# A change to a kernel

A Trainium2 kernel in Tile for eight cores. Each change is traced through the code before it is run; then its result is given, and at the end why.

## The inputs

From the reference program:

~~~python
kernel_name = 'mk_xattn_ffn_d1_seqx_r4_3d6867'
~~~

The reference program's inputs, by name, type and shape, before any split over the cores:

~~~text
x: bfloat16 [8, 512, 256]
ctx_1024: bfloat16 [8, 512, 256]
L0_xattn_w_sim: bfloat16 [768]
L0_xattn_b_sim: bfloat16 [1]
L0_xattn_W_qv: bfloat16 [1024, 256]
L0_xattn_b_qv: bfloat16 [256]
L0_ffn_ln_g: bfloat16 [256]
L0_ffn_ln_b: bfloat16 [256]
L0_ffn_Wq: bfloat16 [256, 1024]
L0_ffn_Wk: bfloat16 [256, 1024]
L0_ffn_Wv: bfloat16 [256, 1024]
L0_ffn_q_scale: bfloat16 [16, 1, 64]
L0_ffn_k_scale: bfloat16 [16, 1, 64]
L0_ffn_Wo: bfloat16 [1024, 256]
L0_ffn_gate_w: bfloat16 [256, 8]
L0_ffn_gate_b: bfloat16 [8]
L0_ffn_w1: bfloat16 [8, 256, 1024]
L0_ffn_b1: bfloat16 [8, 1024]
L0_ffn_w2: bfloat16 [8, 1024, 256]
L0_ffn_b2: bfloat16 [8, 256]
~~~

## The kernel

This version passes the check below.

~~~python
from contextlib import ExitStack
from concourse import bass, mybir
BF = mybir.dt.bfloat16
F32 = mybir.dt.float32
I32 = mybir.dt.int32
ALU = mybir.AluOpType
ACT = mybir.ActivationFunctionType
AX = mybir.AxisListType
B, S, D = 8, 512, 256
NT = S // 128
H, DH = 16, 64
NP = H // 2
E, FF = 8, 1024
NF = FF // 128
EPS = 1e-5
L2EPS = 1e-12
QK = 10.0
SAFE_LOGIT = 60.0
CHUNKS = ((0, 3), (3, 1))
def input_shard_spec():
    ax = ("core_a", "core_b", "hbm")
    return {"x": (ax, None, None), "ctx_1024": (ax, None, None)}
def kernel(tc, ins, outs):
    nc = tc.nc
    out = outs[0]
    V, A, G, T = nc.vector, nc.scalar, nc.gpsimd, nc.tensor
    with (
        tc.sbuf_pool(name="const", bufs=1) as cp,
        tc.sbuf_pool(name="work", bufs=2) as wp,
        ExitStack() as es,
    ):
        ps = es.enter_context(tc.psum_pool(name="ps", bufs=4))
        A.preload_act_table_set("natural_log_exp_and_others")
        x_sb = cp.tile([128, NT, D], BF, name="x_sb")
        ctx_sb = cp.tile([128, NT, D], BF, name="ctx_sb")
        nc.sync.dma_start(out=x_sb[:], in_=ins["x"][0].rearrange("(i p) d -> p i d", p=128))
        nc.scalar.dma_start(out=ctx_sb[:], in_=ins["ctx_1024"][0].rearrange("(i p) d -> p i d", p=128))
        rows = cp.tile([10, 128], BF, name="rows")
        nc.sync.dma_start(out=rows[4:10, :], in_=ins["L0_xattn_w_sim"].rearrange("(a c) -> a c", c=128))
        nc.sync.dma_start(out=rows[0:2, :], in_=ins["L0_ffn_ln_g"].rearrange("(a c) -> a c", c=128))
        nc.sync.dma_start(out=rows[2:4, :], in_=ins["L0_ffn_ln_b"].rearrange("(a c) -> a c", c=128))
        def bcast(name, key, n, eng=None):
            t = cp.tile([128, n], BF, name=name)
            (eng or nc.sync).dma_start(out=t[:], in_=ins[key][:].partition_broadcast(128))
            return t
        wqv = cp.tile([128, 8, D], BF, name="wqv")
        nc.sync.dma_start(out=wqv[:], in_=ins["L0_xattn_W_qv"].rearrange("(k p) d -> p k d", p=128))
        bqv_b = bcast("bqv_b", "L0_xattn_b_qv", D)
        bsim_b = bcast("bsim_b", "L0_xattn_b_sim", 1)
        qkrow = cp.tile([1, 2, H * DH], BF, name="qkrow")
        nc.sync.dma_start(out=qkrow[:, 0, :], in_=ins["L0_ffn_q_scale"].rearrange("h o d -> o (h d)"))
        nc.sync.dma_start(out=qkrow[:, 1, :], in_=ins["L0_ffn_k_scale"].rearrange("h o d -> o (h d)"))
        watt = wp.tile([128, 8192], BF, name="watt", tag="watt", bufs=1)
        def wview(o, k, n):
            return watt[:, o:o + k * n].rearrange("p (k n) -> p k n", k=k)
        wq, wk, wv, wo = wview(0, 2, 1024), wview(2048, 2, 1024), wview(4096, 2, 1024), wview(6144, NP, D)
        for w, key in ((wq, "Wq"), (wk, "Wk")):
            nc.sync.dma_start(out=w, in_=ins["L0_ffn_" + key].rearrange("(k p) d -> p k d", p=128))
        esel = cp.tile([128, 4, 2, DH], BF, name="esel")
        for c in range(4):
            key = "L0_ffn_k_scale" if c % 2 else "L0_ffn_q_scale"
            nc.sync.dma_start(out=esel[32 * c:32 * c + 32, :, :, :].rearrange("p u j d -> p u (j d)"),
                              in_=ins[key].rearrange("(u x j) o d -> x u (o j d)", u=4, x=2)[c // 2].partition_broadcast(32))
        for w, key in ((wv, "Wv"), (wo, "Wo")):
            nc.sync.dma_start(out=w, in_=ins["L0_ffn_" + key].rearrange("(k p) d -> p k d", p=128))
        gw = cp.tile([128, 2, E], BF, name="gw")
        nc.sync.dma_start(out=gw[:], in_=ins["L0_ffn_gate_w"].rearrange("(k p) e -> p k e", p=128))
        gb_b = bcast("gb_b", "L0_ffn_gate_b", E)
        lnb_b = bcast("lnb_b", "L0_ffn_ln_b", D)
        rowsb = cp.tile([64, 128], BF, name="rowsb")
        nc.sync.dma_start(out=rowsb[:], in_=ins["L0_ffn_b1"].rearrange("e (a c) -> (e a) c", c=128))
        b2 = cp.tile([E, D], BF, name="b2")
        nc.sync.dma_start(out=b2[:], in_=ins["L0_ffn_b2"][:])
        w1s, w2s = [], []
        for e in range(E):
            w1 = cp.tile([128, 2, FF], BF, name=f"w1_{e}")
            nc.sync.dma_start(out=w1[:], in_=ins["L0_ffn_w1"][e].rearrange("(k p) f -> p k f", p=128))
            w2 = cp.tile([128, NF, D], BF, name=f"w2_{e}")
            nc.sync.dma_start(out=w2[:], in_=ins["L0_ffn_w2"][e].rearrange("(k p) d -> p k d", p=128))
            w1s.append(w1)
            w2s.append(w2)
        lng_b = bcast("lng_b", "L0_ffn_ln_g", D)
        ident = cp.tile([128, 128], BF, name="ident")
        G.memset(ident[:], 0.0)
        G.affine_select(out=ident[:], in_=ident[:], compare_op=ALU.not_equal, fill=1.0, base=0,
                        pattern=[[-1, 128]], channel_multiplier=1)
        ones_f = cp.tile([128, 128], F32, name="ones_f")
        V.memset(ones_f[:], 1.0)
        identf = cp.tile([128, 128], F32, name="identf")
        G.tensor_copy(identf[:], ident[:])
        bsel = cp.tile([128, 4, 32], BF, name="bsel")
        V.memset(bsel[:], 0.0)
        for u in range(4):
            V.memset(bsel[0:64, u, 2 * u:2 * u + 1], 1.0)
            V.memset(bsel[64:128, u, 2 * u + 1:2 * u + 2], 1.0)
        epsln = cp.tile([128, 3], F32, name="epsln")
        V.memset(epsln[:, 0:1], EPS)
        V.memset(epsln[:, 1:2], EPS * EPS)
        V.memset(epsln[:, 2:3], L2EPS)
        mhalf = cp.tile([128, 1], F32, name="mhalf")
        V.memset(mhalf[:], -0.5)
        def pst(shape, dt, tag="s", bufs=4):
            return ps.tile(shape, dt, name=tag, tag=tag, bufs=bufs)
        def big():
            return pst([128, 1024], F32, "big", 2)
        def sm():
            return pst([128, 512], F32, "s", 4)
        def smb():
            return pst([128, 2, 512], BF, "s", 4)
        def rsqrt(o, i, which, mul=1.0):
            p, n = i.shape[0], i.shape[-1]
            t = wp.tile([128, n], F32, name="lnt", tag=f"lnt{n}", bufs=2)
            A.activation(t[0:p, :], i, ACT.Ln, bias=epsln[0:p, which:which + 1], scale=mul)
            A.activation(o, t[0:p, :], ACT.Exp, scale=-0.5)
        def stats(src, mv):
            st = wp.tile([128, 6], F32, name="bnst", tag="bnst", bufs=4)
            V.bn_stats(out=st[:], in_=src)
            V.bn_aggr(out=mv, in_=st[:])
        def tl(i):
            return slice(i * 128, (i + 1) * 128)
        mv0 = cp.tile([128, NT, 2], F32, name="mv0")
        rs0 = cp.tile([128, NT], F32, name="rs0")
        enc = cp.tile([128, NT, D], BF, name="enc")
        for i2 in range(2):
            for i in (2 * i2, 2 * i2 + 1):
                stats(x_sb[:, i, :], mv0[:, i, :])
            rsqrt(rs0[:, 2 * i2:2 * i2 + 2], mv0[:, 2 * i2:2 * i2 + 2, 1], 0)
        for i in range(NT):
            V.tensor_scalar(out=enc[:, i, :], in0=x_sb[:, i, :], scalar1=mv0[:, i, 0:1], scalar2=rs0[:, i:i + 1],
                            op0=ALU.subtract, op1=ALU.mult)
        xb = wp.tile([128, NT, D], F32, name="xb", tag="xb", bufs=1)
        for i in range(NT):
            G.tensor_tensor(out=xb[:, i, :], in0=x_sb[:, i, :], in1=bqv_b[:], op=ALU.add)
        colp = pst([128, 10], BF)
        T.transpose(colp[:], rows[:], ident[0:10, 0:10])
        cols = cp.tile([128, 10], F32, name="cols")
        V.tensor_copy(cols[:], colp[:])
        w1b = cp.tile([128, 2], BF, name="w1b")
        V.tensor_copy(w1b[:], cols[:, 4:6])
        ctxT = cp.tile([128, 2, S], BF, name="ctxT")
        encT = cp.tile([128, 2, S], BF, name="encT")
        encw = cp.tile([128, 2, S], BF, name="encw")
        p = smb()
        for i in range(NT):
            for dt in range(2):
                T.transpose(p[:, dt, tl(i)], ctx_sb[:, i, tl(dt)], ident[:])
        A.copy(ctxT[:], p[:])
        p = smb()
        for i in range(NT):
            for dt in range(2):
                T.transpose(p[:, dt, tl(i)], enc[:, i, tl(dt)], ident[:])
        V.tensor_scalar(out=encw[:, 0, :], in0=p[:, 0, :], scalar1=cols[:, 8:9], scalar2=cols[:, 6:7],
                        op0=ALU.mult, op1=ALU.add)
        A.activation(encw[:, 1, :], p[:, 1, :], ACT.Identity, bias=cols[:, 7:8], scale=cols[:, 9:10])
        A.copy(encT[:], p[:])
        nmax = cp.tile([128, NT], F32, name="nmax")
        asum = cp.tile([128, NT], F32, name="asum")
        arec = cp.tile([128, NT], F32, name="arec")
        anat = wp.tile([128, 2, NT, S], BF, name="anat", tag="b8", bufs=1)
        An, AT = anat[:, 0], anat[:, 1]
        hqT = cp.tile([128, 2, S], BF, name="hqT")
        ehT = cp.tile([128, 2, S], BF, name="ehT")
        for i in range(NT):
            p = sm()
            for dt in range(2):
                T.matmul(p[:], encw[:, dt, tl(i)], ctxT[:, dt, :], start=dt == 0, stop=dt == 1)
            V.tensor_reduce(out=nmax[:, i:i + 1], in_=p[:], axis=AX.X, op=ALU.max, negate=True)
            a = wp.tile([128, S], BF, name="a_un", tag="a_un", bufs=4)
            A.activation(a[:], p[:], ACT.Exp, bias=nmax[:, i:i + 1], accum_out=asum[:, i:i + 1])
            V.reciprocal(arec[:, i:i + 1], asum[:, i:i + 1])
            V.tensor_scalar(out=An[:, i, :], in0=a[:], scalar1=arec[:, i:i + 1], scalar2=None, op0=ALU.mult)
        bl = sm()
        for i in range(NT):
            for dt in range(2):
                T.matmul(bl[:, i:i + 1], encT[:, dt, tl(i)], w1b[:, dt:dt + 1], start=dt == 0, stop=dt == 1)
        L = cp.tile([128, NT], F32, name="L")
        lmax = cp.tile([128, 1], F32, name="lmax")
        V.scalar_tensor_tensor(out=L[:], in0=bl[:, 0:NT], scalar=bsim_b[:], in1=nmax[:], op0=ALU.add, op1=ALU.subtract)
        V.tensor_reduce(out=lmax[:], in_=L[:], axis=AX.X, op=ALU.max)
        def attn_T(i):
            p = smb()
            for jt in range(NT):
                T.transpose(p[:, 0, tl(jt)], An[:, i, tl(jt)], ident[:])
            dst = AT[:, :, tl(i)]
            src = p[:, 0, :].rearrange("p (a b) -> p a b", a=NT)
            if i % 2:
                V.tensor_copy(dst, src)
            else:
                A.copy(dst, src)
        def hq(i):
            p = sm()
            for dt in range(2):
                for jt in range(NT):
                    T.matmul(p[:, tl(dt)], ctx_sb[:, jt, tl(dt)], AT[:, jt, tl(i)], start=jt == 0, stop=jt == NT - 1)
            pv = p[:, 0:256].rearrange("p (a b) -> p a b", a=2)
            A.copy(hqT[:, :, tl(i)], pv)
            V.tensor_tensor(out=ehT[:, :, tl(i)], in0=pv, in1=encT[:, :, tl(i)], op=ALU.mult)
        attn_T(0)
        attn_T(1)
        p = sm()
        T.transpose(p[0:1, 0:128], lmax[:], identf[:])
        gmax = cp.tile([1, 1], F32, name="gmax")
        V.tensor_reduce(out=gmax[:], in_=p[0:1, 0:128], axis=AX.X, op=ALU.max, negate=True)
        attn_T(2)
        hq(0)
        p = sm()
        T.matmul(p[:, 0:1], ones_f[0:1, :], gmax[:], start=True, stop=True)
        ngm = cp.tile([128, 1], F32, name="ngm")
        V.tensor_copy(ngm[:], p[:, 0:1])
        bp = cp.tile([128, NT], BF, name="bp")
        bsum = cp.tile([128, 1], F32, name="bsum")
        A.activation(bp[:], L[:], ACT.Exp, bias=ngm[:], accum_out=bsum[:])
        attn_T(3)
        hq(1)
        p = sm()
        T.matmul(p[:, 4:5], ones_f[:], bsum[:], start=True, stop=True)
        brec = cp.tile([128, 1], F32, name="brec")
        V.reciprocal(brec[:], p[:, 4:5])
        for dt in range(2):
            for i in range(NT):
                T.matmul(p[:, dt:dt + 1], enc[:, i, tl(dt)], bp[:, i:i + 1], start=i == 0, stop=i == NT - 1)
        hc = cp.tile([128, 2], F32, name="hc")
        V.tensor_scalar(out=hc[:], in0=p[:, 0:2], scalar1=brec[:], scalar2=None, op0=ALU.mult)
        w14 = cp.tile([128, 2, D], BF, name="w14")
        for dt in range(2):
            V.scalar_tensor_tensor(out=w14[:, dt, :], in0=wqv[:, 6 + dt, :], scalar=hc[:, dt:dt + 1], in1=wqv[:, dt, :],
                                   op0=ALU.mult, op1=ALU.add)
        hq(2)
        hq(3)
        x1 = cp.tile([128, NT, D], F32, name="x1")
        mv1 = cp.tile([128, NT, 2], F32, name="mv1")
        rs1 = cp.tile([128, NT], F32, name="rs1")
        hT = cp.tile([128, 2, S], BF, name="hT")
        def to_hT(src, mv, rs, i, dst, which, mul):
            rsqrt(rs[:, i:i + 1], mv[:, i, 1:2], which, mul)
            xh = wp.tile([128, D], BF, name="xh", tag="xh", bufs=3)
            V.tensor_scalar(out=xh[:], in0=src, scalar1=mv[:, i, 0:1], scalar2=rs[:, i:i + 1],
                            op0=ALU.subtract, op1=ALU.mult)
            p = smb()
            for dt in range(2):
                T.transpose(p[:, dt, 0:128], xh[:, tl(dt)], ident[:])
            V.tensor_scalar(out=dst[:, 0, tl(i)], in0=p[:, 0, 0:128], scalar1=cols[:, 0:1], scalar2=cols[:, 2:3],
                            op0=ALU.mult, op1=ALU.add)
            A.activation(dst[:, 1, tl(i)], p[:, 1, 0:128], ACT.Identity, bias=cols[:, 3:4], scale=cols[:, 1:2])
        for i in range(NT):
            p = sm()
            n = 0
            for src, w, o in ((hqT, wqv, 2), (ehT, wqv, 4), (encT, w14, 0)):
                for dt in range(2):
                    T.matmul(p[:, 0:D], src[:, dt, tl(i)], w[:, o + dt, :], start=n == 0, stop=n == 5)
                    n += 1
            V.tensor_tensor(out=x1[:, i, :], in0=p[:, 0:D], in1=xb[:, i, :], op=ALU.add)
            stats(x1[:, i, :], mv1[:, i, :])
            to_hT(x1[:, i, :], mv1, rs1, i, hT, 1, 1.0 + EPS)
        x1b = wp.tile([128, NT, D], F32, name="x1b", tag="xb", bufs=1)
        for i in range(NT):
            G.tensor_tensor(out=x1b[:, i, :], in0=x1[:, i, :], in1=lnb_b[:], op=ALU.add)
        for c in range(4):
            sl = slice(32 * c, 32 * c + 32)
            ev = esel[sl].rearrange("p u j d -> p (u j) d")
            G.tensor_tensor(out=ev, in0=ev, in1=ident[sl, 32 * c:32 * c + 8].unsqueeze(2).to_broadcast([32, 8, DH]),
                            op=ALU.mult)
        b1p = pst([128, 64], BF)
        T.transpose(b1p[:], rowsb[:], ident[0:64, 0:64])
        b1c = cp.tile([128, 64], F32, name="b1c")
        V.tensor_copy(b1c[:], b1p[:])
        raw = [wp.tile([128, NP, S], BF, name="raw", tag="hid", bufs=2) for _ in range(2)]
        rb = [cp.tile([128, S], BF, name=f"rb{h}") for h in range(2)]
        v_sb = cp.tile([128, NT, H, DH + 1], BF, name="v_sb")
        V.memset(v_sb[:, :, :, DH:DH + 1], 1.0)
        oT = wp.tile([128, NP, S], BF, name="oT", tag="b8", bufs=1)
        o_sb = wp.tile([128, NP, NT, 2, DH], BF, name="o_sb", tag="osb", bufs=1)
        o_slots = o_sb[:].rearrange("p a b c d -> p (a b c) d")
        state = {}
        def project_tile(half, k):
            pr, n = 4 * half + k // 2, k % 2
            if k == 0:
                state["n2"] = sm()
            t = 2 * pr + n
            c, u = t % 4, t // 4
            p = sm()
            for dt in range(2):
                T.matmul(p[:], (wq, wk)[n][:, dt, tl(pr)], hT[:, dt, :], start=dt == 0, stop=dt == 1)
            rw = raw[n][:, pr, :]
            if half and n:
                V.tensor_copy(rw, p[:])
            else:
                A.copy(rw, p[:])
            sq = wp.tile([128, S], BF, name="sq", tag="sq", bufs=4)
            (G if (n and half) else V).tensor_tensor(out=sq[:], in0=rw, in1=rw, op=ALU.mult)
            T.matmul(state["n2"][32 * c:32 * c + 32, :], bsel[:, u, :], sq[:], start=u % 2 == 0, stop=u % 2 == 1,
                     tile_position=(0, 32 * c), skip_group_check=True)
            if k == 7:
                rsqrt(rb[half][:], state["n2"][:], 2)
        def project_v(k):
            i, half = divmod(k, 2)
            p = sm()
            for dt in range(2):
                T.matmul(p[:], hT[:, dt, tl(i)], wv[:, dt, half * 512:(half + 1) * 512], start=dt == 0, stop=dt == 1)
            dst = v_sb[:, i, half * 8:half * 8 + 8, 0:DH]
            src = p[:].rearrange("p (h d) -> p h d", d=DH)
            if half:
                A.copy(dst, src)
            else:
                V.tensor_copy(dst, src)
        def normalize(pr):
            res = []
            for n in range(2):
                t = 2 * pr + n
                c, u = t % 4, t // 4
                sl = slice(32 * c, 32 * c + 32)
                p = sm()
                T.matmul(p[:], esel[sl, u, :, :].rearrange("r a b -> r (a b)"), rb[pr // 4][sl, :], start=True, stop=True,
                         tile_position=(32 * c, 0))
                o = wp.tile([128, S], BF, name="qn", tag=f"qn{n}", bufs=3)
                V.tensor_tensor(out=o[:], in0=p[:], in1=raw[n][:, pr, :], op=ALU.mult)
                res.append(o)
            return res
        def scores(dst, qn, kn, hh, kt):
            rows_ = slice(hh * 64, hh * 64 + 64)
            T.matmul(dst, kn[rows_, tl(kt)], qn[rows_, kt * 128:S], start=True, stop=True, tile_position=(hh * 64, 0))
        def mask(view):
            G.affine_select(out=view, in_=view, compare_op=ALU.is_ge, fill=0.0, base=0,
                            pattern=[[0, 2], [1, 128]], channel_multiplier=-1)
        UNITS = {"A": ((0, 0),), "B": ((1, 0), (3, 384)), "C": ((2, 0),)}
        WIDTH = {"A": 512, "B": 512, "C": 256}
        def score_unit(pr, unit, qn, kn):
            w = WIDTH[unit]
            p = big()
            for kt, o in UNITS[unit]:
                for hh in range(2):
                    scores(p[:, hh * 512 + o:hh * 512 + o + 512 - kt * 128], qn, kn, hh, kt)
            P = wp.tile([128, 2, w], BF, name="P" + unit, tag="P" + unit, bufs=2)
            A.activation(P[:], p[:].rearrange("p (a b) -> p a b", a=2)[:, :, 0:w], ACT.Exp, scale=QK)
            for kt, o in UNITS[unit]:
                mask(P[:, :, o:o + 128])
                state[pr, kt] = (P, o)
        def av(pr, qt):
            for hh in range(2):
                slot = (pr * NT + qt) * 2 + hh
                if slot % 7 == 0:
                    state["po"] = sm()
                k = slot % 7
                dst = state["po"][:, k * 65:k * 65 + 65]
                for kt in range(qt + 1):
                    P, o = state[pr, kt]
                    T.matmul(dst, P[:, hh, o + (qt - kt) * 128:o + (qt - kt + 1) * 128], v_sb[:, kt, 2 * pr + hh, :],
                             start=kt == 0, stop=kt == qt)
                if k == 6 or slot == NP * NT * 2 - 1:
                    m = k + 1
                    pv = state["po"][:, 0:m * 65].rearrange("p (k c) -> p k c", c=65)
                    rec = wp.tile([128, 7, 1], F32, name="rec", tag="rec", bufs=3)
                    V.reciprocal(rec[:, 0:m, :], pv[:, :, DH:DH + 1])
                    V.tensor_tensor(out=o_slots[:, slot - k:slot + 1, :], in0=pv[:, :, 0:DH],
                                    in1=rec[:, 0:m, :].to_broadcast([128, m, DH]), op=ALU.mult)
        def transpose_o(pr2):
            p = smb()
            for j in range(2):
                for qt in range(NT):
                    T.transpose(p[:, j, tl(qt)], o_sb[:, 2 * pr2 + j, qt, :, :].rearrange("p a b -> p (a b)"), ident[:])
            if pr2 % 2:
                A.copy(oT[:, 2 * pr2:2 * pr2 + 2, :], p[:])
            else:
                V.tensor_copy(oT[:, 2 * pr2:2 * pr2 + 2, :], p[:])
        for k in range(8):
            project_tile(0, k)
        for k in range(8):
            project_v(k)
        qk = {0: normalize(0), 1: normalize(1)}
        todo = list(range(8))
        for pr in range(NP):
            for unit in "ABC":
                score_unit(pr, unit, *qk[pr])
                if pr:
                    for qt in {"A": (0, 1), "B": (2,), "C": (3,)}[unit]:
                        av(pr - 1, qt)
                if todo:
                    project_tile(1, todo.pop(0))
            if pr + 2 < NP:
                qk[pr + 2] = normalize(pr + 2)
            if pr in (3, 5, 7):
                transpose_o((pr - 3) // 2)
        for qt in range(NT):
            av(NP - 1, qt)
        transpose_o(3)
        mv2 = cp.tile([128, NT, 2], F32, name="mv2")
        rs2 = cp.tile([128, NT], F32, name="rs2")
        h2T = cp.tile([128, 2, S], BF, name="h2T")
        pw = [sm(), sm()]
        for pr in range(NP):
            for i in range(NT):
                T.matmul(pw[i // 2][:, (i % 2) * D:(i % 2 + 1) * D], oT[:, pr, tl(i)], wo[:, pr, :],
                         start=pr == 0 and i % 2 == 0, stop=pr == NP - 1, skip_group_check=True)
        for i in range(NT):
            src = pw[i // 2][:, (i % 2) * D:(i % 2 + 1) * D]
            stats(src, mv2[:, i, :])
            to_hT(src, mv2, rs2, i, h2T, 0, 1.0)
        pg = sm()
        pgv = pg[:, 0:NT * E].rearrange("p (i e) -> p i e", e=E)
        for i in range(NT):
            for dt in range(2):
                T.matmul(pgv[:, i, :], h2T[:, dt, tl(i)], gw[:, dt, :], start=dt == 0, stop=dt == 1)
        gl = cp.tile([128, NT, E], F32, name="gl")
        V.tensor_tensor(out=gl[:], in0=pgv, in1=gb_b[:].unsqueeze(1).to_broadcast([128, NT, E]), op=ALU.add)
        gm = cp.tile([128, NT], F32, name="gm")
        V.tensor_reduce(out=gm[:], in_=gl[:], axis=AX.X, op=ALU.max)
        V.tensor_tensor(out=gl[:], in0=gl[:], in1=gm[:].unsqueeze(2).to_broadcast([128, NT, E]), op=ALU.subtract)
        A.activation(gl[:], gl[:], ACT.Exp)
        gs = cp.tile([128, NT], F32, name="gs")
        V.tensor_reduce(out=gs[:], in_=gl[:], axis=AX.X, op=ALU.add)
        V.reciprocal(gs[:], gs[:])
        gate = cp.tile([128, NT, E], F32, name="gate")
        V.tensor_tensor(out=gate[:], in0=gl[:], in1=gs[:].unsqueeze(2).to_broadcast([128, NT, E]), op=ALU.mult)
        gateb = cp.tile([128, NT, E], BF, name="gateb")
        V.tensor_copy(gateb[:], gate[:])
        acc = cp.tile([128, NT, D], F32, name="acc")
        es.close()
        ps2 = es.enter_context(tc.psum_pool(name="ps2", bufs=1, reuse_waits="tile"))
        def sm2():
            return ps2.tile([128, 512], F32, name="y", tag="y", bufs=3)
        def first_layer(t0, nt, e):
            n = nt * 128
            hid = wp.tile([128, NF, n], BF, name="hid", tag="hid", bufs=2)
            per = 512 // n
            for f in range(NF):
                if f % per == 0:
                    p = ps2.tile([128, 512], F32, name="h", tag="h", bufs=5)
                o = (f % per) * n
                for dt in range(2):
                    T.matmul(p[:, o:o + n], w1s[e][:, dt, tl(f)], h2T[:, dt, t0 * 128:t0 * 128 + n],
                             start=dt == 0, stop=dt == 1)
                if f % per == per - 1:
                    for g in range(f - per + 1, f + 1):
                        o, c = (g % per) * n, e * NF + g
                        A.activation(hid[:, g, :], p[:, o:o + n], ACT.Gelu_apprx_tanh, bias=b1c[:, c:c + 1])
            return hid
        def second_layer(t0, nt, e, hid):
            for i in range(nt):
                p = sm2()
                for f in range(NF):
                    T.matmul(p[:, 0:D], hid[:, f, tl(i)], w2s[e][:, f, :], start=f == 0, stop=f == NF - 1)
                V.scalar_tensor_tensor(out=acc[:, t0 + i, :], in0=p[:, 0:D], scalar=gate[:, t0 + i, e:e + 1],
                                       in1=acc[:, t0 + i, :], op0=ALU.mult, op1=ALU.add)
        def b2_term():
            p = ps2.tile([128, 2, 512], BF, name="y", tag="y", bufs=3)
            for i in range(NT):
                T.transpose(p[0:E, 0, tl(i)], gateb[:, i, :], ident[:])
            gT = cp.tile([E, S], BF, name="gT")
            V.tensor_copy(gT[:], p[0:E, 0, :])
            for i2 in range(2):
                p = sm2()
                for j in range(2):
                    T.matmul(p[:, j * D:(j + 1) * D], gT[:, tl(2 * i2 + j)], b2[:], start=True, stop=True)
                V.tensor_copy(acc[:, 2 * i2:2 * i2 + 2, :], p[:].rearrange("p (a b) -> p a b", a=2))
        mv3 = cp.tile([128, NT, 2], F32, name="mv3")
        rs3 = cp.tile([128, NT], F32, name="rs3")
        mine = cp.tile([128, NT, D], BF, name="mine")
        def finish(c):
            t0, nt = CHUNKS[c]
            for i in range(t0, t0 + nt):
                stats(acc[:, i, :], mv3[:, i, :])
                ve = wp.tile([128, 1], F32, name="ve", tag="ve", bufs=4)
                V.tensor_scalar(out=ve[:], in0=mv3[:, i, 1:2], scalar1=EPS, scalar2=None, op0=ALU.add)
                G.tensor_tensor(out=rs3[:, i:i + 1], in0=ve[:], in1=mhalf[:], op=ALU.pow)
                t = wp.tile([128, D], F32, name="lt", tag="lt", bufs=2)
                V.scalar_tensor_tensor(out=t[:], in0=acc[:, i, :], scalar=mv3[:, i, 0:1], in1=lng_b[:],
                                       op0=ALU.subtract, op1=ALU.mult)
                V.scalar_tensor_tensor(out=mine[:, i, :], in0=t[:], scalar=rs3[:, i:i + 1], in1=x1b[:, i, :],
                                       op0=ALU.mult, op1=ALU.add)
            every = wp.tile([128, 8, nt * D], BF, name="every", tag=("watt", "b8")[c], bufs=1)
            with tc.collective(replica_groups=[list(range(8))], shared_outs=[every[:]], sems=1) as cc:
                (recv,) = cc.sems
                cc.remote_dma_broadcast_einops(every[:], mine[:, t0:t0 + nt, :].rearrange("p i d -> p (i d)"),
                                               remote_sem=recv, repeat="R p f -> S p R f")
                cc.wait_inc(recv, 16, acquire=[every[:]])
            for r0 in range(0, 8, 4):
                eng = nc.sync if r0 else nc.scalar
                for i in range(nt):
                    eng.dma_start(out=out[r0:r0 + 4, tl(t0 + i), :].rearrange("r p d -> p r d"),
                                  in_=every[:, r0:r0 + 4, i * D:(i + 1) * D])
        stages = [(c, e) for c in range(len(CHUNKS)) for e in range(E)]
        hids = {stages[0]: first_layer(*CHUNKS[0], 0)}
        b2_term()
        for k, (c, e) in enumerate(stages):
            if k + 1 < len(stages):
                c2, e2 = stages[k + 1]
                hids[c2, e2] = first_layer(*CHUNKS[c2], e2)
            second_layer(*CHUNKS[c], e, hids[c, e])
            if e == E - 1:
                finish(c)
~~~

## The check

Each version is built for the chip and then run in the instruction-level simulator with its race detector on. The run must end, and the outputs must be finite and agree with the reference within bounds. A version can fail by a data race, a semaphore race, a deadlock, NaN or inf, wrong values, a read of memory that it has not written, or a refusal by the build. The simulator fills memory that was never written with NaN and refuses most reads of bytes that still belong to an earlier tile. Tile gives a tile its slot at its first write; tiles of one tag take their slots in the order in which the code first writes them, while other ready work may be reordered; a deadlock over slots is found when the kernel is built.

## Change 1, to the kernel above

~~~diff
--- before.py
+++ after.py
@@ -88,25 +88,24 @@
         V.memset(ones_f[:], 1.0)
         identf = cp.tile([128, 128], F32, name="identf")
         G.tensor_copy(identf[:], ident[:])
-        bsel = cp.tile([128, 4, 32], BF, name="bsel")
+        bsel = cp.tile([128, 32], BF, name="bsel")
         V.memset(bsel[:], 0.0)
-        for u in range(4):
-            V.memset(bsel[0:64, u, 2 * u:2 * u + 1], 1.0)
-            V.memset(bsel[64:128, u, 2 * u + 1:2 * u + 2], 1.0)
+        V.memset(bsel[0:64, 0:1], 1.0)
+        V.memset(bsel[64:128, 1:2], 1.0)
+        mean_w = cp.tile([128, 128], BF, name="mean_w")
+        V.memset(mean_w[:], 1.0 / D)
         epsln = cp.tile([128, 3], F32, name="epsln")
         V.memset(epsln[:, 0:1], EPS)
         V.memset(epsln[:, 1:2], EPS * EPS)
         V.memset(epsln[:, 2:3], L2EPS)
         mhalf = cp.tile([128, 1], F32, name="mhalf")
         V.memset(mhalf[:], -0.5)
-        def pst(shape, dt, tag="s", bufs=4):
-            return ps.tile(shape, dt, name=tag, tag=tag, bufs=bufs)
-        def big():
-            return pst([128, 1024], F32, "big", 2)
-        def sm():
-            return pst([128, 512], F32, "s", 4)
-        def smb():
-            return pst([128, 2, 512], BF, "s", 4)
+        def pst(shape, dt, tag):
+            return ps.tile(shape, dt, name=tag, tag=tag, bufs={"sc": 4, "s": 2, "n2": 1, "po": 1}[tag])
+        def sm(tag="sc"):
+            return pst([128, 512], F32, tag)
+        def smb(tag="s"):
+            return pst([128, 2, 512], BF, tag)
         def rsqrt(o, i, which, mul=1.0):
             p, n = i.shape[0], i.shape[-1]
             t = wp.tile([128, n], F32, name="lnt", tag=f"lnt{n}", bufs=2)
@@ -131,7 +130,7 @@
         xb = wp.tile([128, NT, D], F32, name="xb", tag="xb", bufs=1)
         for i in range(NT):
             G.tensor_tensor(out=xb[:, i, :], in0=x_sb[:, i, :], in1=bqv_b[:], op=ALU.add)
-        colp = pst([128, 10], BF)
+        colp = pst([128, 10], BF, "s")
         T.transpose(colp[:], rows[:], ident[0:10, 0:10])
         cols = cp.tile([128, 10], F32, name="cols")
         V.tensor_copy(cols[:], colp[:])
@@ -255,46 +254,58 @@
         x1b = wp.tile([128, NT, D], F32, name="x1b", tag="xb", bufs=1)
         for i in range(NT):
             G.tensor_tensor(out=x1b[:, i, :], in0=x1[:, i, :], in1=lnb_b[:], op=ALU.add)
+        jsel = cp.tile([128, 2], BF, name="jsel")
         for c in range(4):
             sl = slice(32 * c, 32 * c + 32)
-            ev = esel[sl].rearrange("p u j d -> p (u j) d")
-            G.tensor_tensor(out=ev, in0=ev, in1=ident[sl, 32 * c:32 * c + 8].unsqueeze(2).to_broadcast([32, 8, DH]),
-                            op=ALU.mult)
-        b1p = pst([128, 64], BF)
+            G.tensor_copy(jsel[sl, :], ident[sl, 32 * c:32 * c + 2])
+        for u in range(4):
+            G.tensor_tensor(out=esel[:, u, :, :], in0=esel[:, u, :, :],
+                            in1=jsel[:].unsqueeze(2).to_broadcast([128, 2, DH]), op=ALU.mult)
+        wsum = cp.tile([128, NP], F32, name="wsum")
+        woc = cp.tile([128, NP, D], BF, name="woc")
+        V.tensor_reduce(out=wsum[:], in_=wo, axis=AX.X, op=ALU.add)
+        G.tensor_scalar(out=wsum[:], in0=wsum[:], scalar1=1.0 / D, scalar2=None, op0=ALU.mult)
+        for pr in range(NP):
+            G.tensor_tensor(out=woc[:, pr, :], in0=wo[:, pr, :], in1=wsum[:, pr:pr + 1].to_broadcast([128, D]),
+                            op=ALU.subtract)
+        b1p = pst([128, 64], BF, "s")
         T.transpose(b1p[:], rowsb[:], ident[0:64, 0:64])
         b1c = cp.tile([128, 64], F32, name="b1c")
         V.tensor_copy(b1c[:], b1p[:])
         raw = [wp.tile([128, NP, S], BF, name="raw", tag="hid", bufs=2) for _ in range(2)]
-        rb = [cp.tile([128, S], BF, name=f"rb{h}") for h in range(2)]
         v_sb = cp.tile([128, NT, H, DH + 1], BF, name="v_sb")
         V.memset(v_sb[:, :, :, DH:DH + 1], 1.0)
         oT = wp.tile([128, NP, S], BF, name="oT", tag="b8", bufs=1)
         o_sb = wp.tile([128, NP, NT, 2, DH], BF, name="o_sb", tag="osb", bufs=1)
-        o_slots = o_sb[:].rearrange("p a b c d -> p (a b c) d")
-        state = {}
-        def project_tile(half, k):
-            pr, n = 4 * half + k // 2, k % 2
-            if k == 0:
-                state["n2"] = sm()
-            t = 2 * pr + n
-            c, u = t % 4, t // 4
-            p = sm()
+        sqs, rbs, qk, prob = {}, {}, {}, {}
+        def project(pr, n, tag="s"):
+            p = sm(tag)
             for dt in range(2):
                 T.matmul(p[:], (wq, wk)[n][:, dt, tl(pr)], hT[:, dt, :], start=dt == 0, stop=dt == 1)
+            return p
+        def square(pr, n, p, early):
             rw = raw[n][:, pr, :]
-            if half and n:
+            sq = wp.tile([128, S], BF, name="sq", tag="sq", bufs=4)
+            if n:
                 V.tensor_copy(rw, p[:])
+                if early:
+                    A.square(sq[:], p[:])
+                else:
+                    G.tensor_tensor(out=sq[:], in0=rw, in1=rw, op=ALU.mult)
             else:
                 A.copy(rw, p[:])
-            sq = wp.tile([128, S], BF, name="sq", tag="sq", bufs=4)
-            (G if (n and half) else V).tensor_tensor(out=sq[:], in0=rw, in1=rw, op=ALU.mult)
-            T.matmul(state["n2"][32 * c:32 * c + 32, :], bsel[:, u, :], sq[:], start=u % 2 == 0, stop=u % 2 == 1,
-                     tile_position=(0, 32 * c), skip_group_check=True)
-            if k == 7:
-                rsqrt(rb[half][:], state["n2"][:], 2)
-        def project_v(k):
+                V.tensor_tensor(out=sq[:], in0=rw, in1=rw, op=ALU.mult)
+            sqs[pr, n] = sq
+        def norms(g):
+            n2 = sm("n2")
+            for c in range(4):
+                T.matmul(n2[32 * c:32 * c + 32, :], bsel[:], sqs[2 * g + c // 2, c % 2][:], start=True, stop=True,
+                         tile_position=(0, 32 * c), skip_group_check=True)
+            rbs[g] = wp.tile([128, S], BF, name="rb", tag="rb", bufs=2)
+            rsqrt(rbs[g][:], n2[:], 2)
+        def project_v(k, tag="s"):
             i, half = divmod(k, 2)
-            p = sm()
+            p = sm(tag)
             for dt in range(2):
                 T.matmul(p[:], hT[:, dt, tl(i)], wv[:, dt, half * 512:(half + 1) * 512], start=dt == 0, stop=dt == 1)
             dst = v_sb[:, i, half * 8:half * 8 + 8, 0:DH]
@@ -303,98 +314,149 @@
                 A.copy(dst, src)
             else:
                 V.tensor_copy(dst, src)
-        def normalize(pr):
-            res = []
+        def normalize(pr, tag="s"):
+            res, pp = [], []
             for n in range(2):
-                t = 2 * pr + n
-                c, u = t % 4, t // 4
+                c = 2 * (pr % 2) + n
                 sl = slice(32 * c, 32 * c + 32)
-                p = sm()
-                T.matmul(p[:], esel[sl, u, :, :].rearrange("r a b -> r (a b)"), rb[pr // 4][sl, :], start=True, stop=True,
-                         tile_position=(32 * c, 0))
+                p = sm(tag)
+                T.matmul(p[:], esel[sl, pr // 2, :, :].rearrange("r a b -> r (a b)"), rbs[pr // 2][sl, :],
+                         start=True, stop=True, tile_position=(32 * c, 0))
+                pp.append(p)
+            for n in range(2):
                 o = wp.tile([128, S], BF, name="qn", tag=f"qn{n}", bufs=3)
-                V.tensor_tensor(out=o[:], in0=p[:], in1=raw[n][:, pr, :], op=ALU.mult)
+                V.tensor_tensor(out=o[:], in0=pp[n][:], in1=raw[n][:, pr, :], op=ALU.mult)
                 res.append(o)
-            return res
-        def scores(dst, qn, kn, hh, kt):
-            rows_ = slice(hh * 64, hh * 64 + 64)
-            T.matmul(dst, kn[rows_, tl(kt)], qn[rows_, kt * 128:S], start=True, stop=True, tile_position=(hh * 64, 0))
-        def mask(view):
-            G.affine_select(out=view, in_=view, compare_op=ALU.is_ge, fill=0.0, base=0,
-                            pattern=[[0, 2], [1, 128]], channel_multiplier=-1)
+            qk[pr] = res
         UNITS = {"A": ((0, 0),), "B": ((1, 0), (3, 384)), "C": ((2, 0),)}
         WIDTH = {"A": 512, "B": 512, "C": 256}
-        def score_unit(pr, unit, qn, kn):
+        def score_unit(pr, unit):
             w = WIDTH[unit]
-            p = big()
+            qn, kn = qk[pr]
+            pp = [sm(), sm()]
             for kt, o in UNITS[unit]:
                 for hh in range(2):
-                    scores(p[:, hh * 512 + o:hh * 512 + o + 512 - kt * 128], qn, kn, hh, kt)
+                    rows_ = slice(hh * 64, hh * 64 + 64)
+                    T.matmul(pp[hh][:, o:o + 512 - kt * 128], kn[rows_, tl(kt)], qn[rows_, kt * 128:S],
+                             start=True, stop=True, tile_position=(hh * 64, 0))
             P = wp.tile([128, 2, w], BF, name="P" + unit, tag="P" + unit, bufs=2)
-            A.activation(P[:], p[:].rearrange("p (a b) -> p a b", a=2)[:, :, 0:w], ACT.Exp, scale=QK)
+            for hh in range(2):
+                A.activation(P[:, hh, :], pp[hh][:, 0:w], ACT.Exp, scale=QK)
             for kt, o in UNITS[unit]:
-                mask(P[:, :, o:o + 128])
-                state[pr, kt] = (P, o)
-        def av(pr, qt):
-            for hh in range(2):
-                slot = (pr * NT + qt) * 2 + hh
-                if slot % 7 == 0:
-                    state["po"] = sm()
-                k = slot % 7
-                dst = state["po"][:, k * 65:k * 65 + 65]
+                view = P[:, :, o:o + 128]
+                G.affine_select(out=view, in_=view, compare_op=ALU.is_ge, fill=0.0, base=0,
+                                pattern=[[0, 2], [1, 128]], channel_multiplier=-1)
+                prob[pr, kt] = (P, o)
+        def av(pr, q2):
+            po = sm("po")
+            for j in range(4):
+                qt, hh = 2 * q2 + j // 2, j % 2
                 for kt in range(qt + 1):
-                    P, o = state[pr, kt]
-                    T.matmul(dst, P[:, hh, o + (qt - kt) * 128:o + (qt - kt + 1) * 128], v_sb[:, kt, 2 * pr + hh, :],
-                             start=kt == 0, stop=kt == qt)
-                if k == 6 or slot == NP * NT * 2 - 1:
-                    m = k + 1
-                    pv = state["po"][:, 0:m * 65].rearrange("p (k c) -> p k c", c=65)
-                    rec = wp.tile([128, 7, 1], F32, name="rec", tag="rec", bufs=3)
-                    V.reciprocal(rec[:, 0:m, :], pv[:, :, DH:DH + 1])
-                    V.tensor_tensor(out=o_slots[:, slot - k:slot + 1, :], in0=pv[:, :, 0:DH],
-                                    in1=rec[:, 0:m, :].to_broadcast([128, m, DH]), op=ALU.mult)
-        def transpose_o(pr2):
+                    P, o = prob[pr, kt]
+                    T.matmul(po[:, j * 65:j * 65 + 65], P[:, hh, o + (qt - kt) * 128:o + (qt - kt + 1) * 128],
+                             v_sb[:, kt, 2 * pr + hh, :], start=kt == 0, stop=kt == qt)
+            pv = po[:, 0:260].rearrange("p (k c) -> p k c", c=65)
+            rec = wp.tile([128, 4, 1], F32, name="rec", tag="rec", bufs=3)
+            V.reciprocal(rec[:], pv[:, :, DH:DH + 1])
+            V.tensor_tensor(out=o_sb[:, pr, 2 * q2:2 * q2 + 2, :, :].rearrange("p a b c -> p (a b) c"), in0=pv[:, :, 0:DH],
+                            in1=rec[:].to_broadcast([128, 4, DH]), op=ALU.mult)
+        def transpose_o(pr):
             p = smb()
-            for j in range(2):
-                for qt in range(NT):
-                    T.transpose(p[:, j, tl(qt)], o_sb[:, 2 * pr2 + j, qt, :, :].rearrange("p a b -> p (a b)"), ident[:])
-            if pr2 % 2:
-                A.copy(oT[:, 2 * pr2:2 * pr2 + 2, :], p[:])
+            for qt in range(NT):
+                T.transpose(p[:, 0, tl(qt)], o_sb[:, pr, qt, :, :].rearrange("p a b -> p (a b)"), ident[:])
+            if pr == NP - 1:
+                V.tensor_copy(oT[:, pr, 0:256], p[:, 0, 0:256])
+                A.copy(oT[:, pr, 256:512], p[:, 0, 256:512])
+            elif pr % 2:
+                A.copy(oT[:, pr, :], p[:, 0, :])
             else:
-                V.tensor_copy(oT[:, 2 * pr2:2 * pr2 + 2, :], p[:])
-        for k in range(8):
-            project_tile(0, k)
-        for k in range(8):
-            project_v(k)
-        qk = {0: normalize(0), 1: normalize(1)}
-        todo = list(range(8))
-        for pr in range(NP):
-            for unit in "ABC":
-                score_unit(pr, unit, *qk[pr])
+                V.tensor_copy(oT[:, pr, :], p[:, 0, :])
+        yT = [None, None]
+        def out_proj(pr, dt):
+            if pr == 0:
+                yT[dt] = sm(("n2", "s")[dt])
+            T.matmul(yT[dt][:], woc[:, pr, tl(dt)], oT[:, pr, :], start=pr == 0, stop=pr == NP - 1)
+        ET = mybir.EngineType
+        with tc.manual_schedule(engines={ET.PE, ET.Activation, ET.DVE, ET.Pool}):
+            pp = [(pr, n, project(pr, n, "sc")) for pr in range(2) for n in range(2)]
+            for pr, n, p in pp:
+                square(pr, n, p, True)
+            project_v(0)
+            project_v(1)
+            norms(0)
+            for n in range(2):
+                square(2, n, project(2, n, "sc"), True)
+            normalize(0, "sc")
+            for n in range(2):
+                square(3, n, project(3, n), True)
+            for pr in range(NP):
+                score_unit(pr, "A")
+                if pr == 0:
+                    project_v(2)
+                    project_v(3)
+                if pr in (2, 4):
+                    norms(1 + pr // 2)
+                if pr < 4:
+                    square(pr + 4, 0, project(pr + 4, 0), False)
                 if pr:
-                    for qt in {"A": (0, 1), "B": (2,), "C": (3,)}[unit]:
-                        av(pr - 1, qt)
-                if todo:
-                    project_tile(1, todo.pop(0))
-            if pr + 2 < NP:
-                qk[pr + 2] = normalize(pr + 2)
-            if pr in (3, 5, 7):
-                transpose_o((pr - 3) // 2)
-        for qt in range(NT):
-            av(NP - 1, qt)
-        transpose_o(3)
-        mv2 = cp.tile([128, NT, 2], F32, name="mv2")
-        rs2 = cp.tile([128, NT], F32, name="rs2")
-        h2T = cp.tile([128, 2, S], BF, name="h2T")
-        pw = [sm(), sm()]
-        for pr in range(NP):
-            for i in range(NT):
-                T.matmul(pw[i // 2][:, (i % 2) * D:(i % 2 + 1) * D], oT[:, pr, tl(i)], wo[:, pr, :],
-                         start=pr == 0 and i % 2 == 0, stop=pr == NP - 1, skip_group_check=True)
-        for i in range(NT):
-            src = pw[i // 2][:, (i % 2) * D:(i % 2 + 1) * D]
-            stats(src, mv2[:, i, :])
-            to_hT(src, mv2, rs2, i, h2T, 0, 1.0)
+                    av(pr - 1, 0)
+                score_unit(pr, "B")
+                if pr == 0:
+                    norms(1)
+                    project_v(4)
+                    project_v(5)
+                if pr + 1 < NP:
+                    normalize(pr + 1)
+                if pr:
+                    av(pr - 1, 1)
+                score_unit(pr, "C")
+                if pr < 4:
+                    square(pr + 4, 1, project(pr + 4, 1), False)
+                if pr == 0:
+                    project_v(6)
+                    project_v(7)
+                if pr > 1:
+                    transpose_o(pr - 2)
+                if pr == 5:
+                    for k in range(3):
+                        out_proj(k, 0)
+                if pr == 7:
+                    for k in range(3, 5):
+                        out_proj(k, 0)
+                    for k in range(5):
+                        out_proj(k, 1)
+            transpose_o(NP - 2)
+            av(NP - 1, 0)
+            for k in (5, 6):
+                for dt in range(2):
+                    out_proj(k, dt)
+            av(NP - 1, 1)
+            transpose_o(NP - 1)
+            for dt in range(2):
+                out_proj(NP - 1, dt)
+            h2T = cp.tile([128, 2, S], BF, name="h2T")
+            sq2 = wp.tile([128, 2, S], BF, name="sq2", tag="sq2", bufs=1)
+            rT = wp.tile([128, S], F32, name="rT", tag="rT", bufs=1)
+            pieces = (slice(0, 384), slice(384, 512))
+            pv2 = []
+            for c, sl in enumerate(pieces):
+                A.square(sq2[:, 0, sl], yT[0][:, sl])
+                yc = wp.tile([128, 384], BF, name="yc", tag="yc", bufs=2)
+                n = sl.stop - sl.start
+                V.tensor_copy(yc[:, 0:n], yT[1][:, sl])
+                V.tensor_tensor(out=sq2[:, 1, sl], in0=yc[:, 0:n], in1=yc[:, 0:n], op=ALU.mult)
+            for c, sl in enumerate(pieces):
+                p = sm()
+                for dt in range(2):
+                    T.matmul(p[:, sl], mean_w[:], sq2[:, dt, sl], start=dt == 0, stop=dt == 1)
+                pv2.append(p)
+            for c, sl in enumerate(pieces):
+                rsqrt(rT[:, sl], pv2[c][:, sl], 0)
+                for dt in range(2):
+                    V.scalar_tensor_tensor(out=h2T[:, dt, sl], in0=yT[dt][:, sl], scalar=cols[:, dt:dt + 1], in1=rT[:, sl],
+                                           op0=ALU.mult, op1=ALU.mult)
+                    V.tensor_scalar(out=h2T[:, dt, sl], in0=h2T[:, dt, sl], scalar1=cols[:, 2 + dt:3 + dt], scalar2=None,
+                                    op0=ALU.add)
         pg = sm()
         pgv = pg[:, 0:NT * E].rearrange("p (i e) -> p i e", e=E)
         for i in range(NT):
~~~

### Trace

1. The hunks in order.
 - `bsel` shrinks to [128,32]; `mean_w` [128,128] BF is new. PSUM tags become `sc` 4, `s` 2, `n2` 1, `po` 1; `sm()` now defaults to `sc`, `smb()` to `s`.
 - `colp` and `b1p` take tag `s`.
 - `jsel` replaces the per-c `esel` mask; `wsum` and `woc` [128,8,256] BF are new; `rb0`/`rb1` leave `cp`.
 - `project`, `square`, `norms`, `normalize`, `score_unit`, `av`, `transpose_o` and `out_proj` are rewritten. New `wp` tags include `rb` 2, `sq2` 1, `rT` 1, `yc` 2.
 - `tc.manual_schedule` fixes the order on four engines. The second LayerNorm moves to a transposed form, with `rsqrt` widths 384 and 128. `mv2` and `rs2` go.

2. PSUM count. 4+2+1+1 = 8 tiles of 2 KiB per partition, the whole 16 KiB. `smb` is 2·512·2 = 2048 bytes, one bank. The pool fits exactly, and `es.close()` still precedes `ps2`.

3. Are the masks and norms right? Head t in group u has h = 4u+2x+j, with `esel` row block c = 2x+n. `normalize` takes c = 2(pr%2)+n and u = pr//2, so pr=5 gives u=2, x=1, heads 10 and 11. `jsel[32c+r, j]` is 1 only for r=j. `norms` puts head j's sum in row 32c+j; `bsel` columns 2..31 are zero, so the other rows become a finite 1e6 after `rsqrt` and meet zero in `esel`. Its four start=True writes are in four quadrants, and the Trainium skill (PSUM) limits the clearing to the written quadrants. Closed.

4. Does `sq` (4 slots) lock up? Group 0 fills four; `norms(0)` reads them. Group 1 fills four: (2,0),(2,1),(3,0),(3,1). At pr=0, `square(4,0,...)` needs a ninth tile before the code reaches `norms(1)`. Its sq writer is `V.tensor_tensor(out=sq[:], in0=rw, in1=rw...)`, so V stops there. What does PE need to reach `norms(1)`? It needs `score_unit(0,"B")`, two `sc` slots from `normalize(0,"sc")`, already consumed by V; and `n2`, released by the first Ln on A. Group 1's squares precede on V and A. The `s` slot of `project(4,0)` is read by `A.copy`, not by the stopped V. With order kept per engine, PE reaches `norms(1)`, releases the slots, and V continues. At pr=2, `norms(2)` precedes `square(6,0)`; at pr=4 `norms(3)` has all four. No cycle under per-engine order.

5. `rb` with 2 slots: `rbs[2]`, at pr=2, replaces `rbs[0]`, last read by `normalize(1)` at pr=0. `rbs[3]`, at pr=4, replaces `rbs[1]`, last read by `normalize(3)` at pr=2. Closed.

6. Long holders. `yT[0]` takes `n2` at pr=5, after `norms(3)` at pr=4. `yT[1]` takes one of two `s` slots at pr=7, after the last `normalize`; `transpose_o(6)` and `transpose_o(7)` share the other one in turn, since slots come from those free. `po` has one slot, and each `av` ends with its V readers before the next. P tiles: PA of pr+1 needs PA of pr-1, finished by `av(pr-1,1)` in trip pr. Closed.

7. Bank sharing. `A.square(sq[:], p[:])` and `V.tensor_copy(rw, p[:])` read one bank, as do the two halves of `transpose_o(7)`. Both go through one tile, whose same-bank accesses by different engines are serialized. The two score row tiles write different `sc` tiles. No collision.

8. Values. `woc` subtracts each row's mean over D, so yT is y minus its mean; 1/256 is exact in bf16 and `mean_w` forms the variance. EPS enters by `which`=0. `h2T` gets y·g·r, then +b. In `V.scalar_tensor_tensor(out=h2T..., in0=yT[dt]...)` only one tensor is from PSUM. `woc` and `wsum` on G touch SBUF only. Every matmul that reads `h2T` stands in the code after its two pieces, 0..384 and 384..512, which cover 512.

9. SBUF. Growth: `woc` 4096, `sq2` 2048, `rT` 512·4 = 2048, `yc` 2·768 = 1536, `lnt384` 2·1536 = 3072, `lnt128` 2·512 = 1024, `mean_w` 256. That is about 14 KB, so the total is due, small tiles padded to 32 bytes.
 - `cp`: inputs and loaded small tiles through `b2` 15456 (`qkrow` 4096 and `wqv` 4096 among them); experts 16·4096 = 65536, giving 80992; through `mean_w` 83104; through `enc` 85280; `ctxT`, `encT`, `encw` and small 91616; `hqT`, `ehT` 95712; small tiles and `w14` 96992; `x1`, `mv1`, `rs1`, `hT` 103200; `jsel`, `wsum`, `woc` 107360; `b1c`, `v_sb` 8320 give 115936; `h2T` 117984; gates 118368; `acc` 122464; `gT`, `mv3`, `rs3`, `mine` 125600.
 - `wp`: `watt` 16384; lnt tags 8320; `bnst` 128; `xb` 4096; `b8` 8192; `a_un` 4096; `xh` 1536; `hid` 16384; `osb` 8192; `sq` 4096; `rb` 2048; `qn0`+`qn1` 6144; PA, PB, PC 10240; `rec` 96; `sq2`, `rT`, `yc` 5632; `ve` 128; `lt` 2048. Sum 97760.
 - Total 223360 bytes.

10. Against what limit? The Trainium skill (SBUF) gives 224 KiB active, about 208 KiB usable once the 16 KiB descriptor scratch is reserved: 212992 bytes. The earlier version sums to 123488 + 85984 = 209472, inside. The new total is over by 10368 bytes. Do any new tags share a slot? `sq2`, `rT`, `yc`, `lnt384` and `lnt128` are tags of their own, and `woc` is a `cp` tile, so nothing is folded. Both pools stay open through the whole kernel. Only if the scratch is not reserved here, 229376 bytes, does it fit.

11. Weighing. Slots, banks, indices and values close; the riskiest of them is the ninth `sq` tile, closed by `norms(1)` depending on nothing behind V's stop. The SBUF total exceeds the stated usable space on every schedule and would be met at build, before any run. The forecast is a refusal for space, with the reservation of the scratch as the remaining doubt.

Verdict before the run: the build refuses it (chance of passing: 42 in 100).

### Result

The version was refused by the build.

~~~text
ValueError: Not enough space for pool "work" with 95.46875 kb per partition, max_allocated=0 in MemoryType.SB. There was 85.1875 kb per partition left
Pool allocated at kernel.py:37
~~~

## Trying a fix

Step 9 found this fault: its `wp` sum is exactly the 95.46875 kb (97760 bytes) of pool "work". The 85.1875 kb left is 87232 bytes, so 10528 must go; step 10's 10368 was slightly low. `woc`, `sq`, `sq2` and `rT` can reuse dead space, 12288 bytes.

~~~diff
--- before.py
+++ after.py
@@ -263,9 +263,8 @@
                             in1=jsel[:].unsqueeze(2).to_broadcast([128, 2, DH]), op=ALU.mult)
         wsum = cp.tile([128, NP], F32, name="wsum")
-        woc = cp.tile([128, NP, D], BF, name="woc")
         V.tensor_reduce(out=wsum[:], in_=wo, axis=AX.X, op=ALU.add)
         G.tensor_scalar(out=wsum[:], in0=wsum[:], scalar1=1.0 / D, scalar2=None, op0=ALU.mult)
         for pr in range(NP):
-            G.tensor_tensor(out=woc[:, pr, :], in0=wo[:, pr, :], in1=wsum[:, pr:pr + 1].to_broadcast([128, D]),
+            G.tensor_tensor(out=wo[:, pr, :], in0=wo[:, pr, :], in1=wsum[:, pr:pr + 1].to_broadcast([128, D]),
                             op=ALU.subtract)
         b1p = pst([128, 64], BF, "s")
@@ -286,5 +285,5 @@
         def square(pr, n, p, early):
             rw = raw[n][:, pr, :]
-            sq = wp.tile([128, S], BF, name="sq", tag="sq", bufs=4)
+            sq = wp.tile([128, S], BF, name="sq", tag="a_un", bufs=4)
             if n:
                 V.tensor_copy(rw, p[:])
@@ -376,5 +375,5 @@
             if pr == 0:
                 yT[dt] = sm(("n2", "s")[dt])
-            T.matmul(yT[dt][:], woc[:, pr, tl(dt)], oT[:, pr, :], start=pr == 0, stop=pr == NP - 1)
+            T.matmul(yT[dt][:], wo[:, pr, tl(dt)], oT[:, pr, :], start=pr == 0, stop=pr == NP - 1)
         ET = mybir.EngineType
         with tc.manual_schedule(engines={ET.PE, ET.Activation, ET.DVE, ET.Pool}):
@@ -436,6 +435,6 @@
                 out_proj(NP - 1, dt)
             h2T = cp.tile([128, 2, S], BF, name="h2T")
-            sq2 = wp.tile([128, 2, S], BF, name="sq2", tag="sq2", bufs=1)
-            rT = wp.tile([128, S], F32, name="rT", tag="rT", bufs=1)
+            sq2 = wp.tile([128, 2, S], BF, name="sq2", tag="PA", bufs=2)
+            rT = wp.tile([128, S], F32, name="rT", tag="PB", bufs=2)
             pieces = (slice(0, 384), slice(384, 512))
             pv2 = []
~~~

`woc` written in place over `wo` raises the space left to 91328 bytes; the shared tags lower "work" to 89568, so 1760 remain. The `a_un` tiles are read out before any `sq`, and the P tiles of pair 6 before `sq2` and `rT`. `wsum` is taken before `wo` changes, and `every` takes `watt` after the last `out_proj`. The doubt left is a fault behind the space refusal, such as the ninth `sq` tile under `tc.manual_schedule`. Chance of passing: 80 in 100.

The patched version passed the check.

The run confirms that the two pools now fit and that no second fault shows, the ninth `sq` tile included; nothing ran on a chip. The patch cures the fault. It gives up the separate `woc` copy, so `every` in `watt` must also wait for the last `out_proj`. The four savings ran together: none is proven alone. `yc` could likewise take tag `qn0` with `bufs=3`, which frees 1536 bytes.

## Why change 1 failed

Both pools open together and stay open, and by the language's rule each tag keeps `bufs` slots of its largest tile. So every new tag counts in full, however short its use. The change adds 14144 bytes net of `rb`, which replaces `rb0` and `rb1`, and gives back 256 with the smaller `bsel` and the removed `mv2` and `rs2`. The 13888 left take the sum from 209472 to 223360; before the change the kernel stayed below the Trainium skill's approximate 208 KiB.

On a chip. The build refuses this version, so no program exists and nothing reaches a chip.

The trace in hindsight. The forecast was right, by the real cause. Steps 9 and 10 decided it.

Step 10's "The new total is over by 10368 bytes" is exact against the 212992 it used, but the build's shortfall is 160 bytes larger. The printed code does not explain that difference.

The result settles the doubt whether the 16 KiB scratch is reserved: it is effectively taken, since 229376 bytes would have fitted. The patched version keeps the order of the `sq`, `rb`, `yT` and `po` code, and its pass agrees with steps 4 to 6, although `sq` now draws its four slots from tag `a_un`.

To carry over. When a change adds `wp` tags and `cp` tiles to a kernel already near 208 KiB, add every tile in bytes for both pools, counting each new `lnt` width as its own tag times `bufs`, and compare with about 208 KiB rather than 224 KiB.
